# A change to a kernel

A Trainium2 kernel in raw Bass. Each change is traced through the code before it is run; then its result is given, and at the end why.

## The inputs

From the reference program:

~~~python
kernel_name = 'mk_xattn_seq_d4_seqx_r8_f4bdc3'
~~~

The reference program's inputs, by name, type and shape:

~~~text
x: float32 [64, 64, 256]
ctx_1024: float32 [64, 64, 128]
pos_1xS: int32 [1, 64]
mask_BxS2_bk0: bool [64, 64]
mask_BxS_ik0: int32 [64, 64]
L0_xattn_W_mem: float32 [256, 128]
L0_xattn_W_gate: float32 [256, 512]
L0_xattn_b_gate: float32 [256]
L0_xattn_norm_w: float32 [256]
L1_xattn_ln_q_g: float32 [256]
L1_xattn_ln_q_b: float32 [256]
L1_xattn_Wq: float32 [256, 1024]
L1_xattn_Wkv: float32 [128, 2048]
L1_xattn_Wo: float32 [1024, 256]
L1_xattn_attn_gate: float32 [1]
L1_xattn_ln_ff_g: float32 [256]
L1_xattn_ln_ff_b: float32 [256]
L1_xattn_W1: float32 [256, 1024]
L1_xattn_W2: float32 [1024, 256]
L1_xattn_ff_gate: float32 [1]
L2_xattn_ln_in_w: float32 [256]
L2_xattn_ln_post_attn_w: float32 [256]
L2_xattn_ln_post_cross_w: float32 [256]
L2_xattn_v_qkv: float32 [256, 768]
L2_xattn_l_qkv: float32 [256, 768]
L2_xattn_v_dense: float32 [256, 256]
L2_xattn_l_dense: float32 [256, 256]
L2_xattn_cq_w: float32 [256, 128]
L2_xattn_ckv_w: float32 [128, 256]
L2_xattn_cdense_w: float32 [128, 256]
L2_xattn_v_gate: float32 [256, 688]
L2_xattn_v_up: float32 [256, 688]
L2_xattn_v_down: float32 [688, 256]
L2_xattn_l_gate: float32 [256, 688]
L2_xattn_l_up: float32 [256, 688]
L2_xattn_l_down: float32 [688, 256]
L3_xattn_ln_in_w: float32 [256]
L3_xattn_ln_post_attn_w: float32 [256]
L3_xattn_ln_post_cross_w: float32 [256]
L3_xattn_v_qkv: float32 [256, 768]
L3_xattn_l_qkv: float32 [256, 768]
L3_xattn_v_dense: float32 [256, 256]
L3_xattn_l_dense: float32 [256, 256]
L3_xattn_cq_w: float32 [256, 128]
L3_xattn_ckv_w: float32 [128, 256]
L3_xattn_cdense_w: float32 [128, 256]
L3_xattn_v_gate: float32 [256, 688]
L3_xattn_v_up: float32 [256, 688]
L3_xattn_v_down: float32 [688, 256]
L3_xattn_l_gate: float32 [256, 688]
L3_xattn_l_up: float32 [256, 688]
L3_xattn_l_down: float32 [688, 256]
~~~

## The kernel

This version passes the check below. Parts that the changes do not touch are left out, as marked.

~~~python
from contextlib import ExitStack
import numpy as np
import concourse.bass as bass
from concourse import mybir
ALU = mybir.AluOpType
ACT = mybir.ActivationFunctionType
F32 = mybir.dt.float32
BF16 = mybir.dt.bfloat16
I32 = mybir.dt.int32
U8 = mybir.dt.uint8
AX_X = mybir.AxisListType.X
P = 128
B, S, D, E = 64, 64, 256, 128
G = 8
GROUPS = B // G
T = G * S
PAIRS = G // 2
DT = D // P
# ... lines 19 to 26 left out
NEG = -3.3e38
EPS_RMS, EPS_LN = 1e-6, 1e-5
GAINS = ["L0_norm_w", "L0_b_gate", "L1_ln_q_g", "L1_ln_q_b", "L1_ln_ff_g", "L1_ln_ff_b",
         "L2_ln_in_w", "L2_ln_post_cross_w", "L2_ln_post_attn_w",
         "L3_ln_in_w", "L3_ln_post_cross_w", "L3_ln_post_attn_w"]
def projection_order():
    uses = [("in", "x", 0), ("in", "x", 1), ("in", "ctx"), ("mem", 0), ("mem", 1), ("memN", 0), ("memN", 1),
            ("gate", 0), ("gate", 1), ("norm", 0)]
    uses += [("mean", 1), ("norm", 1)]
    for j in range(JT):
        uses += [("l1k", j), ("l1v", j), ("l1q", j)]
    uses += [("mean", 2), ("norm", 2)] + [("l1h", j) for j in range(L1_FF // P)]
# ... lines 39 to 47 stand in the diff
    uses += [("out", 0), ("out", 1)]
    return {key: n for n, key in enumerate(uses)}
PROJ = projection_order()
L1_U = 1
def SELF_U(layer):
    return 1 + JT + 16 * (layer - 2)
def CROSS_U(layer):
    return SELF_U(layer) + 8
def xattn_kernel(nc, a, out):
    ctx = ExitStack()
    def sb(name, shape, dt=F32):
        return ctx.enter_context(nc.sbuf_tensor(name, shape, dt))
    def pb(name):
        return ctx.enter_context(nc.psum_tensor(name, [P, T], F32))
# ... lines 62 to 65 left out
    def turn_sem(name):
        s = sem(name)
        sems.append(s)
        return s
# ... lines 70 to 76 left out
    w_qkv, w_dense, w_cq, w_ckv, w_cdense, w_g, w_u, w_down = ({} for _ in range(8))
    for n in (2, 3):
        w_cq[n] = sb(f"w{n}_cq", [P, DT, E])
        w_ckv[n] = sb(f"w{n}_ckv", [P, 2 * E])
        w_cdense[n] = sb(f"w{n}_cdense", [P, D])
        for e in "lv":
            w_qkv[n, e] = sb(f"w{n}_{e}_qkv", [P, DT, 3 * D])
            w_dense[n, e] = sb(f"w{n}_{e}_dense", [P, DT, D])
            w_g[n, e] = sb(f"w{n}_{e}_gate", [P, DT, FF])
# ... lines 86 to 98 stand in the diff
    xT = sb("xT", [P, DT, T])
    ctxT = sb("ctxT", [P, T])
    xn = sb("xn", [P, DT, T])
# ... lines 102 to 114 stand in the diff
    def part(at, *shape):
        n = int(np.prod(shape))
# ... lines 117 to 134 left out
    kbd = part(A_K, 2, 2, 8 * S)
    v_self = part(A_VS, G, 8, 32)
    v_cross = part(A_VC, 2, 2, 8, 32)
    qk = part(A_QK, 4, T)
# ... lines 139 to 146 left out
    o_bank = pb("o_bank")
    acc = [pb("acc0"), pb("acc1")]
    s_const = sem("s_const")
    s_setup = sem("s_setup")
# ... lines 151 to 157 left out
    scores_ready = turn_sem("scores_ready")
    maxed = turn_sem("maxed")
    shifted = turn_sem("shifted")
    exped = turn_sem("exped")
    summed = turn_sem("summed")
    rcp_ready = turn_sem("rcp_ready")
    probs_ready = turn_sem("probs_ready")
    pt_full = turn_sem("pt_full")
    pt_ready = turn_sem("pt_ready")
    pv_done = turn_sem("pv_done")
    o_taken = turn_sem("o_taken")
# ... lines 169 to 172 left out
    bias_ready = turn_sem("bias_ready")
# ... lines 174 to 182 left out
    res_done = turn_sem("res_done")
    centred = turn_sem("centred")
    sq_ready = turn_sem("sq_ready")
# ... lines 186 to 192 stand in the diff
    l1_q_ready = turn_sem("l1_q_ready")
# ... lines 194 to 197 left out
    qk_ready = turn_sem("qk_ready")
    cosined = turn_sem("cosined")
# ... lines 200 to 206 stand in the diff
    silu_ready = turn_sem("silu_ready")
# ... lines 208 to 216 left out
    def fill(pe, key):
        n = PROJ[key]
        if n >= 2:
            pe.wait_ge(proj_free[n % 2], n // 2)
        return proj_bank[n % 2]
    def full(key):
        return proj_full[PROJ[key] % 2]
    def free(key):
        return proj_free[PROJ[key] % 2]
    def wait_full(eng, key):
        n = PROJ[key]
        eng.wait_ge(proj_full[n % 2], n // 2 + 1)
        return proj_bank[n % 2]
    def gain(name, m):
# ... lines 231 to 250 stand in the diff
            q.dma_start(Ebuf[0:S, 2, S:S + 1], a["c_index"]).then_inc(s_const, 16)
            q.dma_start(Ebuf[0:2, 2, 128:256], a["c_parity"]).then_inc(s_const, 16)
            q.dma_start(gate_scalars[:, 0:1], a["L1_attn_gate"].rearrange("(o n) -> o n", o=1).broadcast_to([P, 1])).then_inc(s_const, 16)
# ... lines 254 to 280 left out
                    load_w(w_down[n, e][0:FR, FT - 1, :], down[(FT - 1) * P:FF, :], n)
# ... lines 282 to 293 stand in the diff
            nc.vector.tensor_scalar(wrap, pos, 0.0, float(S), ALU.is_lt, ALU.mult).then_inc(s_table, 1)
            dve.wait_ge(s_table, 2)
            nc.vector.tensor_tensor(pos, pos, wrap, ALU.add).then_inc(s_table, 1)
# ... lines 297 to 305 left out
        def _(pe):
            pe.wait_ge(s_table, 5)
            for n in range(2):
                last = nc.tensor.matmul(proj_bank[0][:, n * S:(n + 1) * S], Ebuf[0:S, 1, n * P:(n + 1) * P],
                                        Ebuf[0:S, 2, 384:384 + S], start=True, stop=True)
# ... lines 311 to 321 stand in the diff
            def _(q):
                q.wait_ge(pv_done, SELF_U(3) + 8)
# ... lines 324 to 328 left out
            @block.tensor
# ... lines 330 to 336 stand in the diff
                        last = nc.tensor.transpose(pt_bank[:, c * P:(c + 1) * P], Ebuf[:, u % 3, c * P:(c + 1) * P], ident[:, :])
# ... lines 338 to 407 left out
                for j in range(JT + 2):
# ... lines 409 to 424 left out
                    if j < JT:
                        u = L1_U + j
                        pe.wait_ge(shifted, u - 1)
                        pe.wait_ge(l1_k_ready, j + 1)
# ... lines 429 to 435 stand in the diff
                                last = mm(sc[64 * r:64 * r + 64, p * P:(p + 1) * P], l1_q[:, j % 2, n * S:(n + 1) * S],
                                          l1_kbd[:, j % 2, n, :], start=False, stop=True, skip_group_check=True)
                        last.then_inc(scores_ready, 1)
# ... lines 439 to 461 left out
                for j in range(NF + 1):
# ... lines 463 to 469 left out
                    if j >= 1:
# ... lines 471 to 474 left out
                        for m in range(DT):
# ... lines 476 to 486 stand in the diff
                            last = mm(by_batch(b[0:rows, :])[:, :, LATE:S], w_v[k], by_batch(src_v[k])[:, :, LATE:S],
                                      start=False, stop=(k == len(w_v) - 1), skip_group_check=True)
                    return last
                def layer(n, every):
                    li = n - 2
# ... lines 492 to 506 stand in the diff
                            p = 2 * i + c
                            for k, (e, src) in enumerate((e, src) for e, src in (("l", xn), ("v", xv)) for _ in range(DT)):
# ... lines 509 to 528 stand in the diff
                    def self_pv(i):
                        u, t, p = SELF_U(n) + i, i // PAIRS, i % PAIRS
                        pe.wait_ge(pt_ready, u + 1)
                        pe.wait_ge(o_taken, u)
                        for c in range(4):
# ... lines 534 to 549 stand in the diff
                                [w_dense[n, "v"][:, k, m * P:(m + 1) * P] for k in range(DT)],
                                [xn[:, k, :] for k in range(DT)], [xv[:, k, :] for k in range(DT)], every
                                ).then_inc(full(("dense", n, m)), 1)
# ... lines 553 to 574 stand in the diff
                    def cross_pv(i):
                        u, p, r8 = CROSS_U(n) + i, i // 2, i % 2
                        pe.wait_ge(pt_ready, u + 1)
                        pe.wait_ge(o_taken, u)
                        pe.wait_ge(vc_ready, 4 * li + p + 1)
                        for r in range(2):
                            for c in range(4):
# ... lines 582 to 587 stand in the diff
                        if i < 8:
# ... lines 589 to 593 left out
                    pe.wait_ge(o_taken, CROSS_U(n) + 8)
                    for m in range(DT):
                        b = fill(pe, ("cdense", n, m))
# ... lines 597 to 604 stand in the diff
                            for key, w in (("g", w_g), ("u", w_u)):
# ... lines 606 to 613 stand in the diff
                            pe.wait_ge(hl_ready, FT * li + t + 1)
                            pe.wait_ge(hv_ready, FT * li + t + 1)
# ... lines 616 to 644 left out
            def _(act):
                A = nc.scalar.activation
# ... lines 647 to 651 left out
                def pt_copy(u, cols):
# ... lines 653 to 655 left out
                    A(PT[:, u % 2, 0:cols], pt_bank[:, 0:cols], ACT.Copy).then_inc(pt_ready, 1)
                def squares(src, ready, count):
# ... lines 658 to 668 stand in the diff
                    act.wait_ge(xT_loaded, m + 1)
                    act.sem_inc(free(("in", "x", m)), 1)
# ... lines 671 to 681 left out
                act.wait_ge(pv_done, 1)
                for m in range(DT):
# ... lines 684 to 689 stand in the diff
                    A(xn[:, m, :], b[:, :], ACT.Sigmoid, bias=gain("L0_b_gate", m)).then_inc(gate_ready, 1)
# ... lines 691 to 699 stand in the diff
                        b = wait_full(act, ("l1k", j))
# ... lines 701 to 713 left out
                    if j >= 1:
                        pt_copy(L1_U + j - 1, T)
# ... lines 716 to 722 stand in the diff
                        act.wait_ge(w2_done, j - 2)
                    A(l1_hid[:, j % 3, :], b[:, :], ACT.Gelu).then_inc(hid_ready, 1)
                    act.wait_ge(hid_ready, j + 1)
                    act.sem_inc(free(("l1h", j)), 1)
# ... lines 727 to 733 stand in the diff
                        act.wait_ge(qk_ready, 4 * li + i + 1)
                        act.sem_inc(free(("qk", n, i)), 1)
                    act.wait_ge(v_zeroed, 1)
                    for i in range(2):
                        b = wait_full(act, ("v", n, i))
                        for r in range(2):
                            for e in range(2):
                                src = b[64 * r:64 * r + 64, :].rearrange("p (c h e d) -> p c h e d", c=2, h=8, e=2)[:, :, :, e, :]
                                dst = v_self[64 * e:64 * e + 64, 4 * i + r:4 * i + r + 3:2, :, 16 * e:16 * e + 16]
# ... lines 743 to 751 left out
                    b = wait_full(act, ("ck", n))
                    A(qk[:, 1, :], b[:, :], ACT.Copy).then_inc(ck_ready, 1)
# ... lines 754 to 789 stand in the diff
                        if j >= 2:
                            act.wait_ge(hv_ready, FT * li + j - 1)
# ... lines 792 to 799 left out
            def _(dve):
                V = nc.vector
                def groups(v, g):
                    return v.rearrange("p (g s) -> p g s", s=S)
                def shift_unit(u, g):
# ... lines 805 to 812 left out
                    V.tensor_tensor(groups(Ebuf[:, u % 3, 0:g * S], g), sc,
# ... lines 814 to 826 stand in the diff
                def plain_norm(n, name, dst, ready):
                    dve.wait_ge(rstd_ready, n + 1)
                    for m in range(DT):
# ... lines 830 to 836 stand in the diff
                V.tensor_tensor(by_batch(is_v[:, :])[:, :, 0:S - 1], same[:, :, 0:S - 1], same[:, :, 1:S], ALU.mult).then_inc(mask_step, 1)
# ... lines 838 to 904 left out
                dve.wait_ge(res_done, 6)
# ... lines 906 to 929 stand in the diff
                        u, t, p = SELF_U(n) + i, i // PAIRS, i % PAIRS
# ... lines 931 to 954 stand in the diff
                        residual(("dense", n, m), m)
                        dve.wait_ge(res_done, 6 * li + 6 + m + 1)
                        dve.sem_inc(free(("dense", n, m)), 1)
                    plain_norm(3 * n - 2, f"L{n}_ln_post_cross_w", xn, xn_ready)
                    def cross_keys(p):
                        if p == 0:
# ... lines 961 to 988 stand in the diff
                        dve.wait_ge(silu_ready, FT * li + j + 1)
                        V.tensor_tensor(silu_g[0:rows, j % 2, :], silu_g[0:rows, j % 2, :], b[0:rows, :], ALU.mult).then_inc(h_ready, 1)
# ... lines 991 to 998 left out
            def _(pool):
                G_ = nc.gpsimd
                def prob_unit(u, g):
# ... lines 1002 to 1031 stand in the diff
                        if j >= 2:
                            pool.wait_ge(down_done, FT * li + j - 1)
# ... lines 1034 to 1040 left out
def kernel(**inputs):
# ... lines 1042 to 1044 left out
    rows = {"x": np.asarray(inputs["x"]).reshape(B * S, D), "ctx": np.asarray(inputs["ctx_1024"]).reshape(B * S, E),
# ... lines 1046 to 1054 left out
    for j in range(P):
        turn[j + half if j % HD < half else j - half, j] = -1.0 if j % HD < half else 1.0
# ... lines 1057 to 1062 stand in the diff
    rows["c_cos_sin"] = np.concatenate([np.cos(angle), np.sin(angle)], 1).astype(np.float32)
# ... lines 1064 to 1073 left out
~~~

## The check

Each version is built for the chip and then run in the instruction-level simulator with its race detector on. The run must end, and the outputs must be finite and agree with the reference within bounds. A version can fail by a data race, a semaphore race, a deadlock, NaN or inf, wrong values, a read of memory that it has not written, or a refusal by the build. The simulator fills memory that was never written with NaN and refuses most reads of bytes that still belong to an earlier tile.

## Change 1, to the kernel above

~~~diff
--- before.py
+++ after.py
@@ -39,9 +39,9 @@
     for layer in (2, 3):
         n = 3 * layer - 3
         uses += [("norm", n)]
-        uses += [("qk", layer, i) for i in range(4)] + [("v", layer, i) for i in range(2)]
-        uses += [("rot", layer, i) for i in range(4)] + [("dense", layer, m) for m in range(DT)]
-        uses += [("ck", layer), ("norm", n + 1), ("cq", layer), ("cv", layer)]
+        uses += [("qk", layer, i) for i in range(4)] + [("rot", layer, i) for i in range(4)]
+        uses += [("v", layer, i) for i in range(2)] + [("dense", layer, m) for m in range(DT)]
+        uses += [("ck", layer), ("norm", n + 1), ("cv", layer), ("cq", layer)]
         uses += [("cdense", layer, m) for m in range(DT)] + [("norm", n + 2)]
         for j in range(FT):
             uses += [("g", layer, j), ("u", layer, j)]
@@ -86,13 +86,17 @@
             w_u[n, e] = sb(f"w{n}_{e}_up", [P, DT, FF])
             w_down[n, e] = sb(f"w{n}_{e}_down", [P, FT, D])
     gains = sb("gains", [P, len(GAINS), DT])
-    gate_scalars = sb("gate_scalars", [P, 2])
-    eps = sb("eps", [P, 2])
+    small = sb("small", [P, 8])
+    gate_scalars = small[:, 0:2]
+    norm_consts = small[:, 4:7]
+    warm = small[:, 7:8]
     ident = sb("ident", [P, P])
     rotate = sb("rotate", [P, P])
     ones = sb("ones", [P, P])
     cos_sin = sb("cos_sin", [P, 2, S])
-    head_rows = sb("head_rows", [P, 2, 8])
+    head_rows = sb("head_rows", [P, 2, 8], BF16)
+    self_sum = sb("self_sum", [P, 32])
+    cross_sum = sb("cross_sum", [P, 48])
     ident_bf = sb("ident_bf", [P, P], BF16)
     causal_bf = sb("causal_bf", [P, S], BF16)
     parity_bf = sb("parity_bf", [2, P], BF16)
@@ -102,13 +106,15 @@
     xv = sb("xv", [P, DT, T])
     is_v = sb("is_v", [P, T], BF16)
     is_l = sb("is_l", [P, T], BF16)
-    early = sb("early", [P, 2])
-    media_raw = sb("media_raw", [2, PAIRS, S], U8)
-    media_bias = sb("media_bias", [2, PAIRS, S], BF16)
+    early = small[:, 2:4]
+    media = sb("media", [P, PAIRS * S // 2])
+    media_bias = media[0:2, :].bitcast(BF16).rearrange("p (a s) -> p a s", s=S)
+    media_words = media[64:66, 0:PAIRS * S // 4].bitcast(I32)
+    media_raw = media[64:66, 0:PAIRS * S // 4].bitcast(U8).rearrange("p (a s) -> p a s", s=S)
     Ebuf = sb("Ebuf", [P, 3, T])
     PT = sb("PT", [P, 2, T])
     row_max = sb("row_max", [P, 2, 8])
-    row_sum = sb("row_sum", [P, 2, 8])
+    row_sum = sb("row_sum", [P, 8])
     row_rcp = sb("row_rcp", [P, 3, 8])
     arena = sb("arena", [P, 7168])
     A_K, A_VS, A_VC, A_QK = 0, 2048, 4096, 5120
@@ -186,7 +192,12 @@
     ln_step = turn_sem("ln_step")
     rstd_ready = turn_sem("rstd_ready")
     norm_step = turn_sem("norm_step")
-    rstd_v_ready = turn_sem("rstd_v_ready")
+    mean_sq_ready = turn_sem("mean_sq_ready")
+    pre_step = turn_sem("pre_step")
+    inverted = turn_sem("inverted")
+    att_split = turn_sem("att_split")
+    att_ready = turn_sem("att_ready")
+    cv_ready = turn_sem("cv_ready")
     xn_ready = turn_sem("xn_ready")
     xv_ready = turn_sem("xv_ready")
     l1_k_ready = turn_sem("l1_k_ready")
@@ -200,7 +211,7 @@
     sined = turn_sem("sined")
     roped = turn_sem("roped")
     v_ready = turn_sem("v_ready")
-    kbd_ready = turn_sem("kbd_ready")
+    kbd_ready = [turn_sem(f"kbd{r}_ready") for r in range(2)]
     cq_ready = turn_sem("cq_ready")
     ck_ready = turn_sem("ck_ready")
     vc_ready = turn_sem("vc_ready")
@@ -231,20 +242,26 @@
         return gains[:, GAINS.index(name), m:m + 1]
     def by_batch(v):
         return v.rearrange("p (b s) -> p b s", s=S)
+    def key_blocks(kind, tile, p, r, slot):
+        return (kbd[:, slot, r, :].rearrange("p (h s) -> p h s", h=8),
+                qk[:, tile, p * P + r * S:p * P + (r + 1) * S].unsqueeze(1).broadcast_to([P, 8, S]),
+                head_rows[:, kind, :].unsqueeze(2).broadcast_to([P, 8, S]))
     def load_group(q, i, done):
         rows = a["x"].rearrange("(g t p) d -> g p t d", g=GROUPS, p=P)[i]
         q.dma_start(x_raw, rows).then_inc(done, 16)
         rows = a["ctx"].rearrange("(g t p) d -> g p t d", g=GROUPS, p=P)[i]
         q.dma_start(ctx_raw, rows).then_inc(done, 16)
         q.dma_start(tt_raw, a["types"].rearrange("(g o t) -> g o t", g=GROUPS, o=1)[i].broadcast_to([P, T])).then_inc(done, 16)
-        q.dma_start(media_raw[:, :, :].bitcast(I32), a["media_mask"].rearrange("(g b r) s -> g r b s", g=GROUPS, r=2)[i]).then_inc(done, 16)
+        q.dma_start(media_words.rearrange("p (a s) -> p a s", a=PAIRS), a["media_mask"].rearrange("(g b r) s -> g r b s", g=GROUPS, r=2)[i]).then_inc(done, 16)
     with nc.Block() as block:
         @block.sync
         def _(q):
             load_group(q, 0, s_first)
             q.dma_start(ident[:, :], a["c_ident"]).then_inc(s_const, 16)
             q.dma_start(rotate[:, :], a["c_rotate"]).then_inc(s_const, 16)
-            q.dma_start(head_rows[:, :, :], a["c_head_rows"]).then_inc(s_const, 16)
+            q.dma_start(Ebuf[:, 0, 64:80], a["c_head_rows"]).then_inc(s_const, 16)
+            q.dma_start(self_sum[:, :], a["c_self_sum"]).then_inc(s_const, 16)
+            q.dma_start(cross_sum[:, :], a["c_cross_sum"]).then_inc(s_const, 16)
             q.dma_start(Ebuf[:, 0, 0:S], a["c_causal"]).then_inc(s_const, 16)
             q.dma_start(Ebuf[0:S, 1, 0:2 * P], a["c_cos_sin"]).then_inc(s_const, 16)
             q.dma_start(Ebuf[0:S, 2, 0:S].bitcast(I32), a["positions"].broadcast_to([S, S])).then_inc(s_const, 16)
@@ -282,12 +299,14 @@
         @block.vector
         def _(dve):
             nc.vector.memset(ones[:, :], 1.0).then_inc(s_setup, 1)
-            nc.vector.memset(eps[:, 0:1], EPS_RMS).then_inc(s_setup, 1)
-            nc.vector.memset(eps[:, 1:2], EPS_LN).then_inc(s_setup, 1)
-            dve.wait_ge(s_const, 16 * (10 + len(GAINS)))
+            nc.vector.memset(norm_consts[:, 0:1], EPS_RMS).then_inc(s_setup, 1)
+            nc.vector.memset(norm_consts[:, 1:2], EPS_LN).then_inc(s_setup, 1)
+            nc.vector.memset(norm_consts[:, 2:3], -0.5).then_inc(s_setup, 1)
+            dve.wait_ge(s_const, 16 * (12 + len(GAINS)))
             nc.vector.tensor_copy(ident_bf[:, :], ident[:, :]).then_inc(s_setup, 1)
             nc.vector.tensor_copy(causal_bf[:, :], Ebuf[:, 0, 0:S]).then_inc(s_setup, 1)
             nc.vector.tensor_copy(parity_bf[:, :], Ebuf[0:2, 2, 128:256]).then_inc(s_setup, 1)
+            nc.vector.tensor_copy(head_rows[:, :, :], Ebuf[:, 0, 64:80].rearrange("p (a h) -> p a h", a=2)).then_inc(s_setup, 1)
             pos, wrap, hot = Ebuf[0:S, 2, 256:256 + S], Ebuf[0:S, 2, 320:320 + S], Ebuf[0:S, 2, 384:384 + S]
             nc.vector.tensor_copy(pos, Ebuf[0:S, 2, 0:S].bitcast(I32)).then_inc(s_table, 1)
             dve.wait_ge(s_table, 1)
@@ -311,11 +330,11 @@
             last.then_inc(s_table, 1)
         @block.scalar
         def _(act):
-            act.wait_ge(s_const, 16 * (10 + len(GAINS)))
+            act.wait_ge(s_const, 16 * (12 + len(GAINS)))
             nc.scalar.activation(gate_scalars[:, :], gate_scalars[:, :], ACT.Tanh).then_inc(s_setup, 1)
         @block.gpsimd
         def _(pool):
-            pool.wait_ge(s_setup, 7)
+            pool.wait_ge(s_setup, 9)
     with nc.Fori(0, GROUPS) as turn:
         with nc.Block() as block:
             @block.sync
@@ -330,7 +349,10 @@
             def _(pe):
                 mm = nc.tensor.matmul
                 def transposes_unit(u, cols):
-                    pe.wait_ge(probs_ready, u + 1)
+                    if u < SELF_U(2):
+                        pe.wait_ge(probs_ready, u + 1)
+                    else:
+                        pe.wait_ge(exped, u + 1)
                     if u >= 1:
                         pe.wait_ge(pt_ready, u)
                     for c in range(cols // P):
@@ -429,7 +451,7 @@
                         pe.wait_ge(l1_q_ready, j + 1)
                         sc = score_bank[u % 2]
                         mm(sc[:, :].rearrange("p (b h s) -> p b h s", b=PAIRS, h=2), parity_bf[:, :],
-                           media_bias[:, :, :].unsqueeze(2).broadcast_to([2, PAIRS, 2, S]), start=True, stop=True)
+                           media_bias.unsqueeze(2).broadcast_to([2, PAIRS, 2, S]), start=True, stop=True)
                         for p in range(PAIRS):
                             for r in range(2):
                                 n = 2 * p + r
@@ -476,11 +498,14 @@
                             last = mm(acc[m][:, :], w_2[:, t, m * P:(m + 1) * P], l1_hid[:, t % 3, :],
                                       start=(t == 0), stop=(t == NF - 1))
                         last.then_inc(w2_done, 1)
-                def experts(b, rows, w_l, w_v, src_l, src_v, every, last_stop=True):
-                    k_rows = P
+                def experts(b, rows, w_l, w_v, src_l, src_v, every, need=None):
                     for k in range(len(w_l)):
+                        if need:
+                            pe.wait_ge(xn_ready, need[0] + k + 1)
                         mm(b[0:rows, :], w_l[k], src_l[k], start=(k == 0), stop=(not every and k == len(w_l) - 1))
                     for k in range(len(w_v)):
+                        if need:
+                            pe.wait_ge(xv_ready, need[1] + k + 1)
                         if every:
                             last = mm(b[0:rows, :], w_v[k], src_v[k], start=False, stop=(k == len(w_v) - 1))
                         else:
@@ -492,15 +517,17 @@
                     pe.wait_ge(w_loaded[n], 16 * (4 + 3 + 8))
                     norm_sums(3 * n - 3, sq_ready, 2 * (3 * n - 3) + 2)
                     xn_base, xv_base = 4 + 6 * li, 4 * li
-                    pe.wait_ge(xn_ready, xn_base + 2)
-                    pe.wait_ge(xv_ready, xv_base + 2)
                     for i in range(4):
                         b = fill(pe, ("qk", n, i))
                         at = (i // 2) * P + (D if i % 2 == 0 else 0)
                         experts(b, P, [w_qkv[n, "l"][:, k, at:at + P] for k in range(DT)],
                                 [w_qkv[n, "v"][:, k, at:at + P] for k in range(DT)],
-                                [xn[:, k, :] for k in range(DT)], [xv[:, k, :] for k in range(DT)], every
-                                ).then_inc(full(("qk", n, i)), 1)
+                                [xn[:, k, :] for k in range(DT)], [xv[:, k, :] for k in range(DT)], every,
+                                (xn_base, xv_base) if i == 0 else None).then_inc(full(("qk", n, i)), 1)
+                    for i in range(4):
+                        b = fill(pe, ("rot", n, i))
+                        pe.wait_ge(qk_ready, 4 * li + i + 1)
+                        mm(b[:, :], rotate[:, :], qk[:, i, :], start=True, stop=True).then_inc(full(("rot", n, i)), 1)
                     for i in range(2):
                         b = fill(pe, ("v", n, i))
                         for c in range(2):
@@ -509,20 +536,16 @@
                                 last = mm(b[:, c * D:(c + 1) * D], src[:, k % DT, p * P:(p + 1) * P],
                                           w_qkv[n, e][:, k % DT, 2 * D:3 * D], start=(k == 0), stop=(k == 3))
                         last.then_inc(full(("v", n, i)), 1)
-                    for i in range(4):
-                        b = fill(pe, ("rot", n, i))
-                        pe.wait_ge(qk_ready, 4 * li + i + 1)
-                        mm(b[:, :], rotate[:, :], qk[:, i, :], start=True, stop=True).then_inc(full(("rot", n, i)), 1)
                     def self_scores(i):
                         u, t, p = SELF_U(n) + i, i // PAIRS, i % PAIRS
                         pe.wait_ge(shifted, u - 1)
                         pe.wait_ge(roped, 4 * li + 2 * t + 2)
-                        pe.wait_ge(kbd_ready, 12 * li + i + 1)
                         sc = score_bank[u % 2]
                         mm(sc[:, :].rearrange("p (h s) -> p h s", h=8), ident_bf[:, :],
                            causal_bf[:, :].unsqueeze(1).broadcast_to([P, 8, S]), start=True, stop=True)
                         for r in range(2):
                             b = 2 * p + r
+                            pe.wait_ge(kbd_ready[r], 12 * li + i + 1)
                             last = mm(sc[64 * r:64 * r + 64, :], qk[:, 2 * t + 1, b * S:(b + 1) * S], kbd[:, i % 2, r, :],
                                       start=False, stop=True, skip_group_check=True)
                         last.then_inc(scores_ready, 1)
@@ -534,16 +557,19 @@
                             for r in range(2):
                                 last = mm(o_bank[32 * c:32 * c + 32, r * S:(r + 1) * S], v_self[:, 2 * p + r, 4 * t + c, :],
                                           PT[:, u % 2, c * P + r * S:c * P + (r + 1) * S], start=True, stop=True)
+                        for c in range(4):
+                            last = mm(o_bank[32 * c:32 * c + 32, P:2 * P], self_sum[:, :], PT[:, u % 2, c * P:(c + 1) * P], start=True, stop=True)
                         last.then_inc(pv_done, 1)
-                    pe.wait_ge(v_ready, 2 * li + 2)
                     for i in range(8 + 3):
                         if i < 8:
                             self_scores(i)
                         if 2 <= i < 10:
                             transposes_unit(SELF_U(n) + i - 2, T)
+                        if i == 3:
+                            pe.wait_ge(v_ready, 2 * li + 2)
                         if i >= 3:
                             self_pv(i - 3)
-                    pe.wait_ge(o_taken, SELF_U(n) + 8)
+                    pe.wait_ge(att_ready, 8 * (li + 1))
                     for m in range(DT):
                         b = fill(pe, ("dense", n, m))
                         experts(b, P, [w_dense[n, "l"][:, k, m * P:(m + 1) * P] for k in range(DT)],
@@ -553,22 +579,22 @@
                     b = fill(pe, ("ck", n))
                     mm(b[:, :], w_ckv[n][:, 0:E], ctxT[:, :], start=True, stop=True).then_inc(full(("ck", n)), 1)
                     norm_sums(3 * n - 2, sq_ready, 2 * (3 * n - 2) + 2)
+                    b = fill(pe, ("cv", n))
+                    for p in range(PAIRS):
+                        last = mm(b[:, p * P:(p + 1) * P], ctxT[:, p * P:(p + 1) * P], w_ckv[n][:, E:2 * E], start=True, stop=True)
+                    last.then_inc(full(("cv", n)), 1)
                     b = fill(pe, ("cq", n))
                     for k in range(DT):
                         pe.wait_ge(xn_ready, xn_base + 3 + k)
                         last = mm(b[:, :], w_cq[n][:, k, :], xn[:, k, :], start=(k == 0), stop=(k == DT - 1))
                     last.then_inc(full(("cq", n)), 1)
-                    b = fill(pe, ("cv", n))
-                    for p in range(PAIRS):
-                        last = mm(b[:, p * P:(p + 1) * P], ctxT[:, p * P:(p + 1) * P], w_ckv[n][:, E:2 * E], start=True, stop=True)
-                    last.then_inc(full(("cv", n)), 1)
                     def cross_scores(i):
                         u, p, r8 = CROSS_U(n) + i, i // 2, i % 2
                         pe.wait_ge(shifted, u - 1)
-                        pe.wait_ge(kbd_ready, 12 * li + 8 + p + 1)
                         sc = score_bank[u % 2]
                         for r in range(2):
                             b = 2 * p + r
+                            pe.wait_ge(kbd_ready[r], 12 * li + 8 + p + 1)
                             last = mm(sc[64 * r:64 * r + 64, :], qk[64 * r8:64 * r8 + 64, 0, b * S:(b + 1) * S],
                                       kbd[64 * r8:64 * r8 + 64, p % 2, r, :], start=True, stop=True)
                         last.then_inc(scores_ready, 1)
@@ -582,6 +608,10 @@
                                 at = 64 * r8 + 32 * (c // 2)
                                 last = mm(o_bank[at:at + 32, r * S:(r + 1) * S], v_cross[:, p % 2, r, 4 * r8 + c, :],
                                           PT[:, u % 2, c * P + r * S:c * P + (r + 1) * S], start=(c % 2 == 0), stop=(c % 2 == 1))
+                        for c in range(4):
+                            at, f = 64 * r8 + 32 * (c // 2), c % 2
+                            last = mm(o_bank[at:at + 32, P:2 * P], cross_sum[:, 16 - 16 * f:48 - 16 * f], PT[:, u % 2, c * P:(c + 1) * P],
+                                      start=(f == 0), stop=(f == 1))
                         last.then_inc(pv_done, 1)
                     pe.wait_ge(cq_ready, li + 1)
                     for i in range(8 + 3):
@@ -597,8 +627,6 @@
                         mm(b[:, :], w_cdense[n][:, m * P:(m + 1) * P], xv[:, 0, :], start=True, stop=True
                            ).then_inc(full(("cdense", n, m)), 1)
                     norm_sums(3 * n - 1, sq_ready, 2 * (3 * n - 1) + 2)
-                    pe.wait_ge(xn_ready, xn_base + 6)
-                    pe.wait_ge(xv_ready, xv_base + 4)
                     for j in range(FT + 1):
                         if j < FT:
                             rows = P if j < FT - 1 else FR
@@ -606,8 +634,8 @@
                                 b = fill(pe, (key, n, j))
                                 experts(b, rows, [w[n, "l"][:, k, j * P:j * P + rows] for k in range(DT)],
                                         [w[n, "v"][:, k, j * P:j * P + rows] for k in range(DT)],
-                                        [xn[:, k, :] for k in range(DT)], [xv[:, k, :] for k in range(DT)], every
-                                        ).then_inc(full((key, n, j)), 1)
+                                        [xn[:, k, :] for k in range(DT)], [xv[:, k, :] for k in range(DT)], every,
+                                        (xn_base + 4, xv_base + 2) if j == 0 and key == "g" else None).then_inc(full((key, n, j)), 1)
                         if j >= 1:
                             t = j - 1
                             rows = P if t < FT - 1 else FR
@@ -658,11 +686,14 @@
                     for m in range(DT):
                         act.wait_ge(ready, count - DT + m + 1)
                         A(Ebuf[:, m, :], src[:, m, :], ACT.Square).then_inc(sq_ready, 1)
-                def rstd(n, which):
+                def mean_square(n):
                     b = wait_full(act, ("norm", n))
-                    A(Ebuf[:, 2, :], b[:, :], ACT.Ln, scale=1.0 / D, bias=eps[:, which:which + 1]).then_inc(free(("norm", n)), 1)
-                    act.wait_ge(free(("norm", n)), PROJ["norm", n] // 2 + 1)
-                    A(Ebuf[:, 2, :], Ebuf[:, 2, :], ACT.Exp, scale=-0.5).then_inc(rstd_ready, 1)
+                    which = 1 if n in (1, 2) else 0
+                    A(Ebuf[:, 2, :], b[:, :], ACT.Identity, scale=1.0 / D, bias=norm_consts[:, which:which + 1]).then_inc(mean_sq_ready, 1)
+                    act.wait_ge(mean_sq_ready, n + 1)
+                    act.sem_inc(free(("norm", n)), 1)
+                def load_table(function):
+                    A(warm[:, :], ones[:, 0:1], function)
                 for m in range(DT):
                     b = wait_full(act, ("in", "x", m))
                     A(xT[:, m, :], b[:, :], ACT.Copy).then_inc(xT_loaded, 1)
@@ -684,6 +715,7 @@
                     A(xv[:, m, :], acc[m][:, :], ACT.Copy).then_inc(l0_ctx_ready, 1)
                 act.wait_ge(l0_ctx_ready, 2)
                 act.sem_inc(acc_free, 1)
+                load_table(ACT.Sigmoid)
                 act.sem_inc(o_taken, 1)
                 for m in range(DT):
                     b = wait_full(act, ("gate", m))
@@ -691,9 +723,10 @@
                     act.wait_ge(gate_ready, m + 1)
                     act.sem_inc(free(("gate", m)), 1)
                 squares(xT, gated, 4)
-                rstd(0, 0)
+                mean_square(0)
                 squares(xn, centred, 2)
-                rstd(1, 1)
+                load_table(ACT.Exp)
+                mean_square(1)
                 act.wait_ge(kbd_zeroed, 1)
                 for j in range(JT + 1):
                     if j < JT:
@@ -716,7 +749,8 @@
                     if j < JT:
                         exp_unit(L1_U + j, T, L1_HD ** -0.5)
                 squares(xn, centred, 4)
-                rstd(2, 1)
+                load_table(ACT.Gelu)
+                mean_square(2)
                 for j in range(L1_FF // P):
                     b = wait_full(act, ("l1h", j))
                     if j >= 3:
@@ -727,7 +761,8 @@
                 for n in (2, 3):
                     li = n - 2
                     squares(xT, res_done, 6 * n - 6)
-                    rstd(3 * n - 3, 0)
+                    load_table(ACT.Exp)
+                    mean_square(3 * n - 3)
                     for i in range(4):
                         b = wait_full(act, ("qk", n, i))
                         A(qk[:, i, :], b[:, :], ACT.Copy).then_inc(qk_ready, 1)
@@ -754,36 +789,23 @@
                     act.wait_ge(ck_ready, li + 1)
                     act.sem_inc(free(("ck", n)), 1)
                     squares(xT, res_done, 6 * n - 4)
-                    rstd(3 * n - 2, 0)
+                    mean_square(3 * n - 2)
+                    b = wait_full(act, ("cv", n))
+                    A(qk[:, 2, :], b[:, :], ACT.Copy).then_inc(cv_ready, 1)
+                    act.wait_ge(cv_ready, li + 1)
+                    act.sem_inc(free(("cv", n)), 1)
                     b = wait_full(act, ("cq", n))
                     A(qk[:, 0, :], b[:, :], ACT.Copy).then_inc(cq_ready, 1)
                     act.wait_ge(cq_ready, li + 1)
                     act.sem_inc(free(("cq", n)), 1)
-                    b = wait_full(act, ("cv", n))
-                    def cross_values(p):
-                        if p >= 2:
-                            act.wait_ge(pv_done, CROSS_U(n) + 2 * p - 2)
-                        for r in range(2):
-                            for e in range(2):
-                                src = b[64 * r:64 * r + 64, p * P:(p + 1) * P].rearrange("p (h f e d) -> p h f e d", h=4, f=2, e=2)[:, :, :, e, :]
-                                dst = v_cross[64 * e:64 * e + 64, p % 2, r, :, :].rearrange("p (h f) c -> p h f c", f=2)
-                                for f in range(2):
-                                    last = A(dst[:, :, f, 16 * f + 8 * e:16 * f + 8 * e + 8], src[:, :, f, :], ACT.Copy)
-                        last.then_inc(vc_ready, 1)
-                    cross_values(0)
                     for i in range(8 + 2):
                         if i < 8:
                             exp_unit(CROSS_U(n) + i, T, CHD ** -0.5)
-                            if i % 2 == 1 and i // 2 + 1 < PAIRS and i // 2 + 1 < 2:
-                                cross_values(i // 2 + 1)
                         if i >= 2:
                             pt_copy(CROSS_U(n) + i - 2, T)
-                            if i % 2 == 1 and 2 <= i // 2 + 0 < PAIRS:
-                                cross_values(i // 2)
-                    act.wait_ge(vc_ready, 4 * li + 4)
-                    act.sem_inc(free(("cv", n)), 1)
                     squares(xT, res_done, 6 * n - 2)
-                    rstd(3 * n - 1, 0)
+                    load_table(ACT.Silu)
+                    mean_square(3 * n - 1)
                     for j in range(FT):
                         rows = P if j < FT - 1 else FR
                         b = wait_full(act, ("g", n, j))
@@ -814,13 +836,13 @@
                                     row_max[:, u % 2, 0:g].unsqueeze(2).broadcast_to([P, g, S]), ALU.subtract).then_inc(shifted, 1)
                 def sum_unit(u, g):
                     dve.wait_ge(exped, u + 1)
-                    if u >= 2:
-                        dve.wait_ge(rcp_ready, u - 1)
-                    V.reduce_sum(row_sum[:, u % 2, 0:g], groups(Ebuf[:, u % 3, 0:g * S], g), AX_X).then_inc(summed, 1)
+                    if u >= 1:
+                        dve.wait_ge(rcp_ready, u)
+                    V.reduce_sum(row_sum[:, 0:g], groups(Ebuf[:, u % 3, 0:g * S], g), AX_X).then_inc(summed, 1)
                     dve.wait_ge(summed, u + 1)
                     if u >= 3:
                         dve.wait_ge(probs_ready, u - 2)
-                    V.reciprocal(row_rcp[:, u % 3, 0:g], row_sum[:, u % 2, 0:g]).then_inc(rcp_ready, 1)
+                    V.reciprocal(row_rcp[:, u % 3, 0:g], row_sum[:, 0:g]).then_inc(rcp_ready, 1)
                 def residual(key, m):
                     b = wait_full(dve, key)
                     V.tensor_tensor(xT[:, m, :], b[:, :], xT[:, m, :], ALU.add).then_inc(res_done, 1)
@@ -830,7 +852,7 @@
                         V.scalar_tensor_tensor(out=dst[:, m, :], in0=xT[:, m, :], scalar=gain(name, m), in1=Ebuf[:, 2, :],
                                                op0=ALU.mult, op1=ALU.mult).then_inc(ready, 1)
                 V.tensor_scalar(Ebuf[:, 0, :], tt_raw, 1.0, None, ALU.is_equal).then_inc(mask_step, 1)
-                V.tensor_scalar(media_bias[:, :, :], media_raw[:, :, :], -NEG, NEG, ALU.mult, ALU.add).then_inc(bias_ready, 1)
+                V.tensor_scalar(media_bias, media_raw, -NEG, NEG, ALU.mult, ALU.add).then_inc(bias_ready, 1)
                 V.memset(by_batch(is_v[:, :])[:, :, S - 1:S], 0.0).then_inc(mask_step, 1)
                 dve.wait_ge(mask_step, 2)
                 same = by_batch(Ebuf[:, 0, :])
@@ -906,24 +928,30 @@
                 dve.sem_inc(acc_free, 1)
                 for n in (2, 3):
                     li = n - 2
-                    def masked_norm(nn, name):
+                    def masked_norm(nn, name, q):
+                        dve.wait_ge(res_done, 2 * nn + 2)
+                        for dst, mask in ((xn, is_l), (xv, is_v)):
+                            for m in range(DT):
+                                V.scalar_tensor_tensor(out=dst[:, m, :], in0=xT[:, m, :], scalar=gain(name, m), in1=mask[:, :],
+                                                       op0=ALU.mult, op1=ALU.mult).then_inc(pre_step, 1)
                         dve.wait_ge(rstd_ready, nn + 1)
-                        V.tensor_tensor(Ebuf[:, 0, :], Ebuf[:, 2, :], is_l[:, :], ALU.mult).then_inc(norm_step, 1)
-                        dve.wait_ge(norm_step, 4 + 2 * li + (nn - 3 * n + 3) // 2 + 1)
-                        for m in range(DT):
-                            V.scalar_tensor_tensor(out=xn[:, m, :], in0=xT[:, m, :], scalar=gain(name, m), in1=Ebuf[:, 0, :],
-                                                   op0=ALU.mult, op1=ALU.mult).then_inc(xn_ready, 1)
-                        dve.wait_ge(rstd_v_ready, 2 * li + (nn - 3 * n + 3) // 2 + 1)
-                        for m in range(DT):
-                            V.scalar_tensor_tensor(out=xv[:, m, :], in0=xT[:, m, :], scalar=gain(name, m), in1=Ebuf[:, 1, :],
-                                                   op0=ALU.mult, op1=ALU.mult).then_inc(xv_ready, 1)
-                    masked_norm(3 * n - 3, f"L{n}_ln_in_w")
-                    for i in range(4):
+                        for e, (dst, ready) in enumerate(((xn, xn_ready), (xv, xv_ready))):
+                            for m in range(DT):
+                                dve.wait_ge(pre_step, 4 * q + 2 * e + m + 1)
+                                V.tensor_tensor(dst[:, m, :], dst[:, m, :], Ebuf[:, 2, :], ALU.mult).then_inc(ready, 1)
+                    masked_norm(3 * n - 3, f"L{n}_ln_in_w", 2 * li)
+                    def rope_sin(i):
                         b = wait_full(dve, ("rot", n, i))
+                        if i >= 2:
+                            dve.wait_ge(roped, 4 * li + i - 1)
                         V.tensor_tensor(by_batch(PT[:, i % 2, :]), by_batch(b[:, :]),
                                         cos_sin[:, 1, :].unsqueeze(1).broadcast_to([P, G, S]), ALU.mult).then_inc(sined, 1)
                         dve.wait_ge(sined, 4 * li + i + 1)
                         dve.sem_inc(free(("rot", n, i)), 1)
+                    rope_sin(0)
+                    for i in range(4):
+                        if i + 1 < 4:
+                            rope_sin(i + 1)
                         dve.wait_ge(cosined, 4 * li + i + 1)
                         V.tensor_tensor(qk[:, i, :], qk[:, i, :], PT[:, i % 2, :], ALU.add).then_inc(roped, 1)
                     def self_keys(i):
@@ -931,24 +959,20 @@
                         dve.wait_ge(roped, 4 * li + 2 * t + 1)
                         if i >= 2:
                             dve.wait_ge(scores_ready, u - 1)
-                        src = by_batch(qk[:, 2 * t, p * P:(p + 1) * P]).unsqueeze(2).broadcast_to([P, 2, 8, S])
-                        rows = head_rows[:, 0, :].unsqueeze(1).unsqueeze(3).broadcast_to([P, 2, 8, S])
-                        V.tensor_tensor(kbd[:, i % 2, :, :].rearrange("p r (h s) -> p r h s", h=8), src, rows, ALU.mult).then_inc(kbd_ready, 1)
+                        V.tensor_tensor(*key_blocks(0, 2 * t, p, 0, i % 2), ALU.mult).then_inc(kbd_ready[0], 1)
                     def self_take(i):
                         u, t, p = SELF_U(n) + i, i // PAIRS, i % PAIRS
                         dve.wait_ge(pv_done, u + 1)
                         at = slice(p * P, (p + 1) * P)
-                        V.tensor_tensor(xn[:, t, at], o_bank[:, 0:P], is_l[:, at], ALU.mult)
-                        V.tensor_tensor(xv[:, t, at], o_bank[:, 0:P], is_v[:, at], ALU.mult).then_inc(o_taken, 1)
+                        V.reciprocal(xn[:, t, at], o_bank[:, P:2 * P]).then_inc(inverted, 1)
+                        dve.wait_ge(inverted, 16 * li + i + 1)
+                        V.tensor_tensor(xn[:, t, at], xn[:, t, at], o_bank[:, 0:P], ALU.mult).then_inc(o_taken, 1)
                     self_keys(0)
-                    dve.wait_ge(v_ready, 2 * li + 2)
                     for i in range(8 + 3):
                         if i + 1 < 8:
                             self_keys(i + 1)
                         if i < 8:
                             shift_unit(SELF_U(n) + i, 8)
-                        if 1 <= i < 9:
-                            sum_unit(SELF_U(n) + i - 1, 8)
                         if i >= 3:
                             self_take(i - 3)
                     for m in range(DT):
@@ -961,28 +985,28 @@
                             dve.wait_ge(ck_ready, li + 1)
                         if p >= 2:
                             dve.wait_ge(scores_ready, CROSS_U(n) + 2 * p - 2)
-                        src = by_batch(qk[:, 1, p * P:(p + 1) * P]).unsqueeze(2).broadcast_to([P, 2, 8, S])
-                        rows = head_rows[:, 1, :].unsqueeze(1).unsqueeze(3).broadcast_to([P, 2, 8, S])
-                        V.tensor_tensor(kbd[:, p % 2, :, :].rearrange("p r (h s) -> p r h s", h=8), src, rows, ALU.mult).then_inc(kbd_ready, 1)
+                        V.tensor_tensor(*key_blocks(1, 1, p, 0, p % 2), ALU.mult).then_inc(kbd_ready[0], 1)
                     def cross_take(i):
                         u, p, r8 = CROSS_U(n) + i, i // 2, i % 2
                         dve.wait_ge(pv_done, u + 1)
-                        V.tensor_copy(xv[64 * r8:64 * r8 + 64, 0, p * P:(p + 1) * P], o_bank[64 * r8:64 * r8 + 64, 0:P]).then_inc(o_taken, 1)
+                        rows = slice(64 * r8, 64 * r8 + 64)
+                        v = xv[rows, 0, p * P:(p + 1) * P]
+                        V.reciprocal(v, o_bank[rows, P:2 * P]).then_inc(inverted, 1)
+                        dve.wait_ge(inverted, 16 * li + 8 + i + 1)
+                        V.tensor_tensor(v, v, o_bank[rows, 0:P], ALU.mult).then_inc(o_taken, 1)
                     cross_keys(0)
                     for i in range(8 + 3):
                         if i % 2 == 0 and i // 2 + 1 < PAIRS:
                             cross_keys(i // 2 + 1)
                         if i < 8:
                             shift_unit(CROSS_U(n) + i, 8)
-                        if 1 <= i < 9:
-                            sum_unit(CROSS_U(n) + i - 1, 8)
                         if i >= 3:
                             cross_take(i - 3)
                     for m in range(DT):
                         residual(("cdense", n, m), m)
                         dve.wait_ge(res_done, 6 * li + 8 + m + 1)
                         dve.sem_inc(free(("cdense", n, m)), 1)
-                    masked_norm(3 * n - 1, f"L{n}_ln_post_attn_w")
+                    masked_norm(3 * n - 1, f"L{n}_ln_post_attn_w", 2 * li + 1)
                     for j in range(FT):
                         rows = P if j < FT - 1 else FR
                         b = wait_full(dve, ("u", n, j))
@@ -1002,30 +1026,69 @@
                     pool.wait_ge(rcp_ready, u + 1)
                     v = Ebuf[:, u % 3, 0:g * S].rearrange("p (g s) -> p g s", s=S)
                     G_.tensor_tensor(v, v, row_rcp[:, u % 3, 0:g].unsqueeze(2).broadcast_to([P, g, S]), ALU.mult).then_inc(probs_ready, 1)
+                def rstd(n):
+                    pool.wait_ge(mean_sq_ready, n + 1)
+                    G_.tensor_tensor(Ebuf[:, 2, :], Ebuf[:, 2, :], norm_consts[:, 2:3].broadcast_to([P, T]), ALU.pow).then_inc(rstd_ready, 1)
                 G_.memset(arena[:, A_K:A_K + 2048], 0.0).then_inc(kbd_zeroed, 1)
                 prob_unit(0, PAIRS)
                 pool.wait_ge(pv_done, 1)
                 G_.memset(arena[:, A_QK:A_QK + 2048], 0.0).then_inc(vbd_zeroed, 1)
+                rstd(0)
+                rstd(1)
                 for j in range(JT):
                     prob_unit(L1_U + j, 8)
                 pool.wait_ge(wo_done, JT)
                 G_.memset(arena[:, A_VS:A_VS + 3072], 0.0).then_inc(v_zeroed, 1)
+                rstd(2)
                 pool.wait_ge(masks_ready, 1)
                 for n in (2, 3):
                     li = n - 2
-                    def late_rstd(nn):
-                        pool.wait_ge(rstd_ready, nn + 1)
-                        G_.tensor_tensor(Ebuf[:, 1, :], Ebuf[:, 2, :], is_v[:, :], ALU.mult).then_inc(rstd_v_ready, 1)
-                    late_rstd(3 * n - 3)
+                    rstd(3 * n - 3)
                     for i in range(4):
                         pool.wait_ge(full(("rot", n, i)), PROJ["rot", n, i] // 2 + 1)
                         v = by_batch(qk[:, i, :])
                         G_.tensor_tensor(v, v, cos_sin[:, 0, :].unsqueeze(1).broadcast_to([P, G, S]), ALU.mult).then_inc(cosined, 1)
-                    for i in range(8):
-                        prob_unit(SELF_U(n) + i, 8)
-                    for i in range(8):
-                        prob_unit(CROSS_U(n) + i, 8)
-                    late_rstd(3 * n - 1)
+                    for i in range(8 + 3):
+                        if i < 8:
+                            t, p = i // PAIRS, i % PAIRS
+                            pool.wait_ge(roped, 4 * li + 2 * t + 1)
+                            if i >= 2:
+                                pool.wait_ge(scores_ready, SELF_U(n) + i - 1)
+                            G_.tensor_tensor(*key_blocks(0, 2 * t, p, 1, i % 2), ALU.mult).then_inc(kbd_ready[1], 1)
+                        if i >= 3:
+                            k = i - 3
+                            t, at = k // PAIRS, slice(k % PAIRS * P, (k % PAIRS + 1) * P)
+                            pool.wait_ge(o_taken, SELF_U(n) + k + 1)
+                            G_.tensor_tensor(xv[:, t, at], xn[:, t, at], is_v[:, at], ALU.mult).then_inc(att_split, 1)
+                            pool.wait_ge(att_split, 8 * li + k + 1)
+                            G_.tensor_tensor(xn[:, t, at], xn[:, t, at], is_l[:, at], ALU.mult).then_inc(att_ready, 1)
+                    def cross_keys(p):
+                        if p == 0:
+                            pool.wait_ge(ck_ready, li + 1)
+                        if p >= 2:
+                            pool.wait_ge(scores_ready, CROSS_U(n) + 2 * p - 2)
+                        G_.tensor_tensor(*key_blocks(1, 1, p, 1, p % 2), ALU.mult).then_inc(kbd_ready[1], 1)
+                    def cross_values(p):
+                        if p == 0:
+                            pool.wait_ge(cv_ready, li + 1)
+                        if p >= 2:
+                            pool.wait_ge(pv_done, CROSS_U(n) + 2 * p - 2)
+                        for r in range(2):
+                            for e in range(2):
+                                src = qk[64 * r:64 * r + 64, 2, p * P:(p + 1) * P].rearrange("p (h f e d) -> p h f e d", h=4, f=2, e=2)[:, :, :, e, :]
+                                dst = v_cross[64 * e:64 * e + 64, p % 2, r, :, :].rearrange("p (h f) c -> p h f c", f=2)
+                                for f in range(2):
+                                    last = G_.tensor_copy(dst[:, :, f, 16 * f + 8 * e:16 * f + 8 * e + 8], src[:, :, f, :])
+                        last.then_inc(vc_ready, 1)
+                    cross_keys(0)
+                    cross_keys(1)
+                    rstd(3 * n - 2)
+                    cross_values(0)
+                    cross_values(1)
+                    for p in range(2, PAIRS):
+                        cross_keys(p)
+                        cross_values(p)
+                    rstd(3 * n - 1)
                     for j in range(FT):
                         rows = P if j < FT - 1 else FR
                         pool.wait_ge(h_ready, FT * li + j + 1)
@@ -1057,6 +1120,8 @@
     rows["c_rotate"] = turn
     lane = np.arange(P)
     rows["c_head_rows"] = np.stack([lane[:, None] // HD == np.arange(8), (lane[:, None] % 64) // CHD == np.arange(8)], 1).astype(np.float32)
+    rows["c_self_sum"] = (np.arange(32)[None, :] // 16 == lane[:, None] // 64).astype(np.float32)
+    rows["c_cross_sum"] = (np.arange(48)[None, :] // 8 == 2 + lane[:, None] // 64).astype(np.float32)
     rows["c_causal"] = np.where(np.arange(S)[None, :] <= (lane % S)[:, None], 0.0, NEG).astype(np.float32)
     inv = (1.0 / np.float32(10000.0) ** (np.arange(0, HD, 2, dtype=np.float32) / np.float32(HD))).astype(np.float32)
     angle = np.outer(np.arange(S, dtype=np.float32), inv)[:, (lane % HD) % half]
~~~

### Trace

1. Inventory, in diff order.
- `projection_order`: "rot" moves before "v", and "cv" before "cq", so proj banks and counts shift.
- SBUF: `small` [P,8] holds gate_scalars, early, norm_consts and warm. `head_rows` becomes BF16. New `self_sum` and `cross_sum`. `media` packs raw and bias. `row_sum` drops to one slot.
- Semaphores: six new ones replace `rstd_v_ready`; `kbd_ready` becomes a pair.
- Setup: two more DMAs, head_rows staged in `Ebuf[:, 0, 64:80]`, counts 12 and 9.
- PE: `transposes_unit` waits on exped or probs_ready; `experts` takes `need`; rot precedes v; sum matmuls go to o_bank columns 128:256; cv precedes cq.
- ACT: `mean_square` replaces rstd, `load_table` is added, cross_values goes.
- DVE: one-slot sums, a new `masked_norm`, `rope_sin`, half of the keys, reciprocal in the takes.
- Pool: `rstd` by pow, the other key half, the attention split, cross_values.
- Host: two new constant arrays.

2. Setup counts. Two DMAs are added, so 10 becomes 12. The old seven setup increments were three memsets, three copies and the Tanh; a -0.5 memset and a head_rows copy make nine. `Ebuf[:, 0, 64:80]` begins where the 64-column causal staging ends. `c_head_rows` is built as [P,2,8] and its new destination is [P,16]; how the host array becomes a DRAM tensor is left out, so this stays a small open doubt.

3. Packed tiles. In `small`, columns 0:2, 2:4, 4:7 and 7:8 are disjoint. `media` has 128 fp32 columns. The bias takes rows 0:2 as 256 bf16, which is 4 × 64. The raw bytes take rows 64:66, 64 words, which is 256 bytes. The rows are disjoint, and the one vector instruction has a single tensor input, so no two-input quadrant question arises.

4. Projection banks. PE order is now qk 0..3, rot 0..3, v 0..1, dense, ck, norm, cv, cq, the same as the list. Rot 0 needs qk 2 freed by ACT, and v 0 needs rot 2 freed by DVE. `rope_sin(2)` waits `roped >= 4li+1`, which follows rot 0 alone. ACT takes ck, norm, cv, cq in that order. No cycle comes from the reordering.

5. `row_sum` in one slot. Unit 0 has no wait. Unit 1 waits `rcp_ready >= 1`, so the reciprocal of unit 0 has read the slot before it is overwritten. The last softmax units of layer 1 follow the same rule. Closed by `dve.wait_ge(rcp_ready, u)`.

6. Pool `rstd`. ACT writes `Ebuf[:, 2, :]` and increments mean_sq_ready. Pool waits n+1, raises to -0.5 in place and increments rstd_ready. The indices run 0, 1, 2, then 3, 4, 5 and 6, 7, 8 on both engines. Norms 1 and 2 use EPS_LN, as before. The operands are all SBUF, as GpSimd requires. The Trainium skill does not say whether pow is offered on that engine.

7. `masked_norm`, the new first line: `dve.wait_ge(res_done, 2 * nn + 2)`. Which values does res_done have there? The printed increment is in `residual`: `V.tensor_tensor(xT[:, m, :], ...).then_inc(res_done, 1)`, run by DVE. Before the layer loop DVE waits `res_done, 6`. In layer 2 (li = 0) the dense residuals are confirmed by `dve.wait_ge(res_done, 6 * li + 6 + m + 1)`, values 7 and 8; the cdense residuals by `6 * li + 8 + m + 1`, values 9 and 10.

The first call is `masked_norm(3 * n - 3, ...)` with n = 2, so nn = 3 and the wait is for 8. Values 7 and 8 come only from the dense residuals, which stand later in DVE's own program.

8. Is the count perhaps 8 already? ACT gives an independent count: `squares(xT, res_done, 6 * n - 6)` uses 6 as the total for norm 3. It waits 5 and 6 for m = 0 and 1. The next calls use 6n-4 = 8 for norm 4, after dense, and 6n-2 = 10 for norm 5, after cdense. So the total due before norm nn is 2·nn: 6, 8, 10 in layer 2 and 12, 14, 16 in layer 3. The expression 2·nn + 2 suits sq_ready, where squares(xT) for norm 0 and two centred squares have also counted: `norm_sums(3 * n - 3, sq_ready, 2 * (3 * n - 3) + 2)`. For res_done it is two too high. The second call, nn = 5, would ask for 12 where 10 exists.

9. Can another engine supply the missing two? The printed `residual` runs on DVE only, and layer 2's dense residual needs `wait_full(dve, ("dense", 2, m))`. PE issues dense after `pe.wait_ge(att_ready, 8 * (li + 1))`, which needs the self-attention units. Those need xn and xv: with i = 0, `experts` waits `xn_ready >= xn_base + 1`, and xn_ready is raised inside `masked_norm`, beyond the blocked wait. PE waits on DVE, and DVE waits on an event in its own future.

ACT can complete squares and mean_square(3), and Pool can complete rstd(3), but neither raises res_done in the printed lines. ACT then stops on the qk full count and Pool on the rot full count. Hidden lines would have to raise it by two more, yet the printed waits 6, 7, 8 fix the count.

10. Remaining places, briefly. kbd: DVE fills r = 0 and Pool r = 1, and PE waits for each one separately at `kbd_ready[r]`, 12 increments a layer. o_bank: sums use columns 128:256 and the values 0:128; in the cross sum start and stop pair up over c for each 32-row quadrant with the value groups already closed. The takes wait pv_done, then o_taken gates the next PE write. Pool's `att_split` wait orders the xv product before xn is overwritten in place. `qk[:, 2, :]` receives cv only after cv is full, behind dense and so behind all self scores. vc_ready sits on the last of the Pool copies, and each Q7 core takes its instructions in order. None of these changes the finding.

11. `load_table` writes one column of `small` that nothing reads. `key_blocks` multiplies fp32 by bf16 into fp32, from SBUF only. Before layer 2 the changed waits all find their increments, so the run should get as far as the first masked norm.

12. Weighing. The wait for 8 with only 6 possible is certain on every schedule, in the first turn, at the entry of layer 2. The head_rows shape and Pool pow are only possible refusals at build. The forecast is a deadlock: DVE stops at `res_done >= 8`, with PE, ACT and Pool queued behind it.

Verdict before the run: it deadlocks (chance of passing: 4 in 100).

### Result

The version deadlocked.

~~~text
DeadlockException: Deadlock detected!
simulate(): machine quiescent with 51 timeline(s) still parked — deadlock:
  core 0 I-1985: parked on SemWait { wait: SyncWait { sync_type: semaphore, id: 151, ant_name: Some("xn_ready"), wait_mode: sem_ge_imm, wait_value: Some(5), wait_reg: None }, receive_overhead_ns: 29 }
  core 0 I-3471: parked on SemWait { wait: SyncWait { sync_type: semaphore, id: 109, ant_name: Some("proj1_full"), wait_mode: sem_ge_imm, wait_value: Some(24), wait_reg: None }, receive_overhead_ns: 8 }
  core 0 I-4079: parked on SemWait { wait: SyncWait { sync_type: semaphore, id: 139, ant_name: Some("res_done"), wait_mode: sem_ge_imm, wait_value: Some(8), wait_reg: None }, receive_overhead_ns: 7 }
[cut]
~~~

## Trying a fix

Steps 7 to 9 found this fault: the parked `res_done` wait for 8 is DVE's first `masked_norm`, `xn_ready` 5 is PE's `experts`, and `proj1_full` 24 is likely a consumer behind PE. The message is cut. The wait must ask for 2·nn, which serves both calls of each layer.

~~~diff
--- before.py
+++ after.py
@@ -930,5 +930,5 @@
                     li = n - 2
                     def masked_norm(nn, name, q):
-                        dve.wait_ge(res_done, 2 * nn + 2)
+                        dve.wait_ge(res_done, 2 * nn)
                         for dst, mask in ((xn, is_l), (xv, is_v)):
                             for m in range(DT):
~~~

The four masked norms now wait for 6, 10, 12 and 16, exactly the residuals finished before each, so `xT` is still ordered and DVE goes on to raise `xn_ready`. The main risk is code never reached before: the left-out waits in `shift_unit` and `exp_unit` may count `probs_ready` or `rcp_ready`, which stop before layer 2. The printed key, value, take and sum counts agree, so a pass is likely. Chance of passing: 87 in 100.

The patched version failed with a data race.

~~~text
RaceCondition: Serialization hazard (Pool instruction with Q7 core 4 writing SBUF partitions 64-79 then Pool instruction with Q7 core 0 writing SBUF partitions 64-79): the earlier instruction is Pool instruction #52 and engine Pool is only synchronized with Pool instructions through #49 when the current instruction issues; two Q7 cores both reading, or both writing, the same 16 SBUF partitions at the same time can corrupt data and hang the Pool engine (seen on trn2 hardware). Make the Pool engine wait for the earlier instruction's completion before it issues the current one.
Earlier instruction:
I-4772 :  PL TensorTensor wait:S[mean_sq_ready]>=5 out=[dt.float32@Ebuf_set+1024:[[1536, 128], [1, 512]]] in=[dt.float32@Ebuf_set+1024:[[1536, 128], [1, 512]], dt.float32@small_set+6:[[8, 128], [0, 512]]] op=AluOpType.pow  update:S[rstd_ready]++1
Current instruction:
[cut]
~~~

### A second try, on top of the first

The first cause was right: its deadlock is gone, and a race it hid now shows. The earlier instruction is layer 2's `rstd(3 * n - 2)`, a pow over 128 partitions, on which Q7 core 4 writes 64-79. The current instruction is cut; likely it is a `G_.tensor_copy` in `cross_values(0)` with e = 1: its output starts at partition 64, so core 0 writes 64-79. Sources with r = 1 make the same clash for reads. Change 1 moved these copies from ACT to Pool without waits. Every switch between full-width and 64-partition work gets one: `rstd_ready` 3n-1 before the first copies, `kbd_ready[1]` 12·li+8+p+1 after `cross_keys(p)`, `vc_ready` 4·li+p before it for p of 2 or more, and 4·li+4 before the last `rstd`. Copies among themselves put no two cores on one partition group.

~~~diff
--- before.py
+++ after.py
@@ -1068,10 +1068,13 @@
                         if p >= 2:
                             pool.wait_ge(scores_ready, CROSS_U(n) + 2 * p - 2)
+                            pool.wait_ge(vc_ready, 4 * li + p)
                         G_.tensor_tensor(*key_blocks(1, 1, p, 1, p % 2), ALU.mult).then_inc(kbd_ready[1], 1)
                     def cross_values(p):
                         if p == 0:
                             pool.wait_ge(cv_ready, li + 1)
+                            pool.wait_ge(rstd_ready, 3 * n - 1)
                         if p >= 2:
                             pool.wait_ge(pv_done, CROSS_U(n) + 2 * p - 2)
+                            pool.wait_ge(kbd_ready[1], 12 * li + 8 + p + 1)
                         for r in range(2):
                             for e in range(2):
@@ -1089,4 +1092,5 @@
                         cross_keys(p)
                         cross_values(p)
+                    pool.wait_ge(vc_ready, 4 * li + 4)
                     rstd(3 * n - 1)
                     for j in range(FT):
~~~

Each added wait counts increments that earlier Pool instructions make, so none can deadlock, and each completes the last instruction before a switch of partition layout. Cores take their shares in order, so earlier Pool work is finished too. `cross_values(1)` follows only copies and needs nothing. The feed-forward code after the last `rstd` is partly left out but likely starts at partition 0. Remaining risks are a further hidden hazard in cross-attention, the second turn or the values. Chance of passing: 82 in 100.

The patched version passed the check.

The pass confirms both repairs together; no run tested the four added waits separately, and the patched version was not run on a chip. The patch cures both faults and keeps the change, giving up the Q7 cores' running ahead between keys, copies and `rstd`. "Without waits" is too wide: `cross_values` already had `cv_ready` and `pv_done`; waits on Pool's own work were missing. "Likely starts at partition 0" guessed at left-out lines.

## Why change 1 failed

The first deciding rule, a wait whose only increments lie behind it, comes from the code. Before the change `masked_norm` had no `res_done` wait. It read `xT` only after its `rstd_ready` wait, and that increment follows ACT's squares, which wait for the residuals. The change puts products of `xT` in front of the `rstd_ready` wait. The hang page of the Trainium skill lists unsatisfiable waits as a cause of hangs, so a chip would hang too (not run).

The second rule is the simulator's: two Q7 cores must not both read, or both write, the same 16 partitions at once. Before the change ACT made these copies, and it has no Q7 cores. By the message, the hazard on a chip is corrupt data or a hung Pool engine.

The trace in hindsight. The forecast was right, by the true cause. Step 7 decided it; steps 8 and 9 confirmed it. The trace missed the second fault: step 10 judged the Pool copies by each core's own order, which does not keep two cores off the same partitions. Two wordings are false. The first is step 5's "Unit 0 has no wait"; `sum_unit` waits `exped >= 1` and `summed >= 1` there, and the `rcp_ready` wait is absent. The second is step 4's "which follows rot 0 alone": DVE issues `rope_sin(1)`, which waits for rot 1, before the add that raises `roped` to 4li+1; rot 1 does not depend on rot 2, so step 4's conclusion stands. Step 5's claim about layer 1 and step 11's "Before layer 2 the changed waits all find their increments" rested on left-out lines; the patched version ran to the end, which bears them out. The build doubts in steps 2 and 6, the head_rows shape and Pool `pow`, are settled: the program was built and ran.

To carry over. When a wait is added at the head of a helper that several norms call, compute its value at each call and compare it with the increments that can arrive before it: those earlier in that engine's own program, and those of other engines that do not depend on what follows the wait; a formula that fits one counter, here `sq_ready`, may be two too high for another. When work moves to Pool, also compare the start partitions of each instruction with those of the earlier Pool instructions not yet waited for, and wait where two cores would meet on the same partitions.
